# A change to a kernel

A Trainium2 kernel in raw Bass. Each change is traced through the code before it is run; then its result is given, and at the end why.

## The inputs

From the reference program:

~~~python
kernel_name = 'mk_seq_postln_d1_jaxref_r8_549e9b'
_drawn_inputs = setup_inputs
def setup_inputs(seed: int=0):
    np.random.seed(seed)
    _w = jnp.asarray
    def _L0_attn_setup():
        import jax, jax.numpy as jnp
        import numpy as np
        HEAD_NUM = 16
        NEG_BIG = 1000000.0
        key = jax.random.key(seed)
        ks = jax.random.split(key, 5)
        E = 128
        B, S = (1, 512)
        x = jax.random.normal(ks[0], (B, S, E), dtype=jnp.float32)
        W1 = jax.random.normal(ks[1], (E, 3 * E), dtype=jnp.float32) * (1.0 / np.sqrt(E))
        b1 = jax.random.normal(ks[2], (3 * E,), dtype=jnp.float32) * 0.02
        Wp = jax.random.normal(ks[3], (E, E), dtype=jnp.float32) * (1.0 / np.sqrt(E))
        bp = jax.random.normal(ks[4], (E,), dtype=jnp.float32) * 0.02
        return {'x': x, 'W1': W1, 'b1': b1, 'Wp': Wp, 'bp': bp}
    _L0_attn_in = _L0_attn_setup()
    def _L0_ffn_setup():
        import jax, jax.numpy as jnp
        import numpy as np
        DIM = 128
        def _reference_tuple_inner(x, W_r, W_k, W_v, mu_r, mu_k):
            B, T, C = x.shape
            x_prev = jnp.concatenate([jnp.zeros((B, 1, C), x.dtype), x[:, :-1, :]], axis=1)
            xr = mu_r * x + (1.0 - mu_r) * x_prev
            xk = mu_k * x + (1.0 - mu_k) * x_prev
            r = jax.nn.sigmoid(jnp.einsum('btc,dc->btd', xr, W_r))
            k = jnp.einsum('btc,dc->btd', xk, W_k)
            k_act = jnp.square(jax.nn.relu(k))
            out = r * jnp.einsum('btc,dc->btd', k_act, W_v)
            new_state = x[:, -1, :]
            return (out, new_state)
        key = jax.random.key(seed)
        ks = jax.random.split(key, 6)
        B, T, C = (8, 256, DIM)
        x = jax.random.normal(ks[0], (B, T, C), dtype=jnp.float32)
        s = 1.0 / np.sqrt(C)
        W_r = jax.random.uniform(ks[1], (C, C), jnp.float32, -s, s)
        W_k = jax.random.uniform(ks[2], (C, C), jnp.float32, -s, s)
        W_v = jax.random.uniform(ks[3], (C, C), jnp.float32, -s, s)
        mu_r = jax.random.uniform(ks[4], (C,), jnp.float32)
        mu_k = jax.random.uniform(ks[5], (C,), jnp.float32)
        return {'x': x, 'W_r': W_r, 'W_k': W_k, 'W_v': W_v, 'mu_r': mu_r, 'mu_k': mu_k}
    _L0_ffn_in = _L0_ffn_setup()
    _d = {'L0_attn_x': _L0_attn_in['x'], 'L0_attn_W1': _L0_attn_in['W1'], 'L0_attn_b1': _L0_attn_in['b1'], 'L0_attn_Wp': _L0_attn_in['Wp'], 'L0_attn_bp': _L0_attn_in['bp'], 'L0_ffn_W_r': _L0_ffn_in['W_r'], 'L0_ffn_W_k': _L0_ffn_in['W_k'], 'L0_ffn_W_v': _L0_ffn_in['W_v'], 'L0_ffn_mu_r': _L0_ffn_in['mu_r'], 'L0_ffn_mu_k': _L0_ffn_in['mu_k']}
    _x0 = _d['L0_attn_x']
    _d['L0_attn_x'] = jax.random.normal(jax.random.fold_in(jax.random.key(seed), 1), (16, 512, 128), dtype=_x0.dtype)
    del _x0
    return _d
def setup_inputs(seed=0):
    import zlib
    import numpy as np
    out = dict(_drawn_inputs(seed))
    spreads = {}
    factors = {'L0_attn_b1': 3.065, 'L0_attn_bp': 2.784, 'L0_ffn_W_r': 3.182, 'L0_ffn_mu_r': 6.298}
    for name, (base, spread) in spreads.items():
        noise = np.random.default_rng([zlib.crc32(name.encode()), seed]).standard_normal(out[name].shape)
        drawn = base * np.exp(spread * noise) if base else spread * noise
        out[name] = jnp.asarray(drawn.astype(out[name].dtype))
    for name, factor in factors.items():
        out[name] = (out[name] * factor).astype(out[name].dtype)
    return out
~~~

## The kernel

This version passes the check below. Parts that the changes do not touch are left out, as marked.

~~~python
from contextlib import ExitStack
import concourse.bass as bass
from concourse import mybir
F32 = mybir.dt.float32
BF16 = mybir.dt.bfloat16
ACT = mybir.ActivationFunctionType
ALU = mybir.AluOpType
AX_X = mybir.AxisListType.X
P = 128
BATCH, SEQ, E = 16, 512, 128
HEADS, DH = 16, 8
PAIRS = HEADS // 2
BLK = 64
NBLK = SEQ // BLK
TT = SEQ // P
CHUNKS = NBLK // 2 + 1
GROUPS = 2 * CHUNKS
QUARTET = 4
TERMS = 6 * DH
MROWS = 2
LEADING = 3 * DH
PARTS = 3
# ... lines 23 to 40 stand in the diff
def active(stage, b):
    return not is_static(b) or 0 <= b + OFFSET[stage] < BATCH
def before(stage, b):
    n = b + OFFSET[stage]
    return min(max(n, 0), BATCH) if is_static(b) else n
def spare_before(b, name=None):
    n = 0
    for stage in ("A", "S", "T", "D", "E"):
        uses = sum(s == stage for s, _ in SPARE_USES.values())
        n = n + uses * before(stage, b)
    for _, (stage, use) in sorted(SPARE_USES.items()):
        if use == name:
            break
# ... lines 54 to 59 stand in the diff
    return [(NBLK - 1 - c, 0, BLK * (NBLK - c)), (c - 1, BLK * (NBLK - c), BLK * c)]
def exp_chunk(c):
# ... lines 62 to 64 left out
def block_program(nc, x, W1, b1, Wp, bp, Wr, Wk, Wv, mu_r, mu_k, consts, out):
    with ExitStack() as ctx:
        def sb(name, shape, dt=F32):
            return ctx.enter_context(nc.sbuf_tensor(name, shape, dt))
        def ps(name, shape):
            return ctx.enter_context(nc.psum_tensor(name, shape, F32))
        def sem(name):
# ... lines 72 to 97 stand in the diff
        rowmax = sb("rowmax", [P, 2, PAIRS, NBLK])
        negmax = sb("negmax", [QUARTET * NBLK, P])
# ... lines 100 to 107 stand in the diff
        stats = sb("stats", [P, 2, TT, 6])
# ... lines 109 to 114 stand in the diff
        scaled = sb("scaled", [P, 2, SEQ])
# ... lines 116 to 123 stand in the diff
        result = sb("result", [P, TT, E])
        tps = ps("tps", [P, 2, SEQ])
        sps = ps("sps", [P, 2, 2, SEQ])
        ops = ps("ops", [P, SEQ])
        spare = ps("spare", [P, SEQ])
# ... lines 129 to 135 stand in the diff
        setup_act = sem("setup_act")
        setup_dve = sem("setup_dve")
        armed = sem("armed")
        xa_in = sem("xa_in")
        xres_in = sem("xres_in")
# ... lines 141 to 151 stand in the diff
        max_high = sem("max_high")
        max_split = sem("max_split")
# ... lines 154 to 157 left out
        masked_first = sem("masked_first")
        masked = sem("masked")
# ... lines 160 to 171 stand in the diff
        scaled_done = sem("scaled_done")
# ... lines 173 to 186 stand in the diff
            if is_static(value):
                if value > 0:
                    eng.wait_ge(semaphore, value)
            else:
                value = eng.to_reg(value)
# ... lines 192 to 197 stand in the diff
            with eng.Fori(LOOP_FROM, LOOP_TO, 2) as b:
                step(b, LOOP_FROM % 2)
# ... lines 200 to 203 left out
        @block.sync
        def _(sp):
# ... lines 206 to 211 stand in the diff
                (mus[:, 0:1], mu_r.rearrange("(n o) -> n o", o=1)),
# ... lines 213 to 224 stand in the diff
                    for qk_i, operand, order in ((0, qop, (0, 0, 1)), (1, kop, (2, 1, 2))):
                        src = d_parts[par, qk_i, hh, prs]
                        for i, part in enumerate(order):
                            sp.dma_start(operand[r + DH * i:r + DH * i + DH, par, prs, :],
# ... lines 229 to 235 stand in the diff
                wait(sp, max_out, 16 * (count + 1))
                for hh in range(2):
                    r = BLK * hh + TERMS
                    sp.dma_start(qop[r:r + MROWS, par, QUARTET * half:QUARTET * half + QUARTET, :],
                                 d_max[half, :, hh].rearrange("i r q -> i (r q)")).then_inc(max_in[half], 16)
            def step(b, par):
                other = 1 - par
                if active("S", b):
# ... lines 244 to 262 stand in the diff
                    sp.dma_start(xa[:, other], x[b + OFFSET["X"]].rearrange("(t p) e -> p t e", p=P)).then_inc(xa_in, 16)
                if active("D", b):
# ... lines 265 to 304 stand in the diff
                return nc.tensor.transpose(spare[0:QUARTET * NBLK, 0:P], src, ident)
            def tokens_by_weights(tokensT, weights):
                for t in range(TT):
                    last = nc.tensor.matmul(spare[:, P * t:P * t + P], tokensT[:, P * t:P * t + P], weights,
                                            start=True, stop=True)
                return last
            def spare_use(b, par, g, place):
# ... lines 312 to 314 left out
                wait(pe, spare_read, spare_before(b, use))
                if use == "xT":
                    wait(pe, xa_in, 16 * (before("A", b) + 1))
# ... lines 318 to 326 stand in the diff
                elif use == "max1":
                    wait(pe, s_reduced, 2 * GROUPS * (before("T", b) + 1))
                    last = rowmax_transpose(par, 1)
# ... lines 330 to 346 stand in the diff
                elif use == "gate":
                    last = tokens_by_weights(mixed[:, 0], wffT[:, 0, :])
# ... lines 349 to 351 left out
                last.then_inc(spare_written, 1)
            def t_chunk(b, par, g, i):
                n = 4 * GROUPS * before("T", b) + 4 * g + i
                half, c = divmod(g, CHUNKS)
                if c == 0 and i == 0:
                    wait(pe, max_in[half], 32 * (before("T", b) + 1))
# ... lines 358 to 366 left out
            def s_chunk(b, par, g, i):
                n = 2 * GROUPS * before("S", b) + 2 * g + i
                half, c = divmod(g, CHUNKS)
                if c == 0 and i == 0:
                    wait(pe, ops_in[half], 256 * (before("S", b) + 1))
                wait(pe, s_reduced, n - 1)
                for k in range(2):
# ... lines 374 to 381 left out
                                             skip_group_check=True)
                    for j, (a, off, w) in enumerate(blocks):
# ... lines 384 to 395 stand in the diff
                    for t in range(QUARTET):
                        last = nc.tensor.matmul(ops[32 * t:32 * t + 32, BLK * a:SEQ],
                                                vop[:, par, a, :, :, QUARTET * half + t].rearrange("k s d -> k (s d)"),
                                                probs[:, g % 2, t, off:off + w],
                                                start=c == 0, stop=c == CHUNKS - 1, skip_group_check=True)
                last.then_inc(pv_done, 1)
            def step(b, par):
                for g in range(GROUPS):
# ... lines 404 to 410 left out
                        t_chunk(b, par, g, 2)
                        t_chunk(b, par, g, 3)
# ... lines 413 to 435 stand in the diff
                    m = 2 * n + (0 if use == "max0" else 1)
# ... lines 437 to 447 stand in the diff
                    wait(act, mixed_done, 2 * n)
                    ins = nc.scalar.copy(hT[:, 1:SEQ + 1], spare[:])
                elif use == "key":
# ... lines 451 to 458 stand in the diff
                half, c = divmod(g, CHUNKS)
                if i == 0:
                    wait(act, pv_done, GROUPS * n + g - 1)
                wait(act, t_done, 4 * GROUPS * n + 4 * g + i + 1)
# ... lines 463 to 490 stand in the diff
            dve.wait_ge(vop_cleared, 1)
            for par in range(2):
# ... lines 493 to 499 stand in the diff
                order = "c (h p d) -> c h p d" if i < 2 else "c (h d p) -> c h p d"
                nc.vector.tensor_copy(
# ... lines 502 to 512 stand in the diff
                half, c = divmod(g, CHUNKS)
# ... lines 514 to 517 left out
                last.then_inc(s_reduced, 1)
            def layer_norm_moments(src, i, n, ready, value, done_stats, done_moments):
                wait(dve, ready, value)
                for t in range(TT):
                    last = nc.vector.bn_stats(out=stats[:, i, t, :], in_=src[:, t, :])
                last.then_inc(done_stats, 1)
# ... lines 524 to 526 left out
                last.then_inc(done_moments, 1)
            def spare_use(b, par, g, place):
                stage, use = SPARE_USES.get((g, place), (None, None))
                if stage is None or not active(stage, b):
# ... lines 531 to 546 stand in the diff
                    wait(dve, spare_written, written)
# ... lines 548 to 582 stand in the diff
            nc.gpsimd.memset(vop[:], 0.0).then_inc(vop_cleared, 1)
            pool.wait_ge(armed, 1)
            def mask_group(b, g):
                n = before("T", b)
                wait(pool, exp_done, 4 * GROUPS * n + 4 * g + 4)
                for hh in range(2):
                    if hh == 1:
                        wait(pool, masked_first, GROUPS * n + g + 1)
                    for _, off, _ in exp_chunk(g % CHUNKS):
                        v = probs[0:BLK * (hh + 1), g % 2, :, off:off + BLK]
# ... lines 593 to 638 stand in the diff
                        .then_inc(mixed_done, 1)
            def step(b, par):
# ... lines 641 to 663 stand in the diff
                        n = before("D", b)
# ... lines 665 to 686 stand in the diff
INPUTS = ["L0_attn_x", "L0_attn_W1", "L0_attn_b1", "L0_attn_Wp", "L0_attn_bp",
# ... lines 688 to 700 left out
~~~

## The check

Each version is built for the chip and then run in the instruction-level simulator with its race detector on. The run must end, and the outputs must be finite and agree with the reference within bounds. A version can fail by a data race, a semaphore race, a deadlock, NaN or inf, wrong values, a read of memory that it has not written, or a refusal by the build. The simulator fills memory that was never written with NaN and refuses most reads of bytes that still belong to an earlier tile. The race detector takes semaphore waits and drains, with what follows from them, as order. Queue order serves between TensorE's matmuls and transposes, except in the row-tile case below; on another engine it does not order a compute instruction's write after an earlier compute instruction's read, whatever the distance. It also counts as data races, when nothing orders them, two engines on one PSUM bank and 32-partition quadrant, reads included; two matmuls from different row tiles of one tiling mode into one bank and quadrant; and two Pool instructions in which different Q7 cores both read or both write the same 16 partitions, the cores being counted from each operand's start partition. A wait on an engine's compute instruction covers its earlier compute instructions. Most reads of SBUF or PSUM bytes last written under another tensor's name are refused, padding included.

## Change 1, to the kernel above

~~~diff
--- before.py
+++ after.py
@@ -23,18 +23,18 @@
 EPS = 1e-5
 MASKED = -1e30
 SCALE = DH ** -0.5
-C_IDENT, C_SUMS, C_DUP, C_MASK, C_END = 0, 128, 256, 384, 448
+C_IDENT, C_DUP, C_MASK, C_END = 0, 128, 256, 320
 OFFSET = {"X": 3, "A": 2, "S": 1, "T": 0, "D": -1, "E": -2}
 FIRST_STEP, LOOP_FROM, LOOP_TO, LAST_STEP = -3, 2, 12, 17
 SPARE_USES = {
-    (0, 0): ("T", "max1"), (0, 1): ("A", "xT"),
-    (1, 0): ("A", "q"), (1, 1): ("A", "k"),
-    (2, 0): ("E", "key"), (2, 1): ("D", "sums0"),
-    (3, 0): ("E", "gate"), (3, 1): ("D", "sums1"),
-    (4, 0): ("E", "value"), (4, 1): ("A", "v"),
-    (5, 0): ("S", "max0"),
-    (6, 0): ("D", "project"),
-    (8, 0): ("D", "hT"),
+    (0, 0): ("A", "xT"), (0, 1): ("A", "q"),
+    (1, 0): ("T", "max1"), (1, 1): ("A", "k"),
+    (2, 0): ("E", "hT"), (2, 1): ("D", "sums0"),
+    (3, 0): ("D", "sums1"), (3, 1): ("S", "v"),
+    (4, 0): ("E", "key"), (4, 1): ("E", "gate"),
+    (5, 0): ("D", "attnT"), (5, 1): ("S", "max0"),
+    (6, 0): ("E", "value"),
+    (7, 0): ("D", "project"),
 }
 def is_static(b):
     return isinstance(b, int)
@@ -54,6 +54,9 @@
         if name is not None and active(stage, b):
             n = n + 1
     return n
+def last_use(b, name):
+    stage = next(s for s, use in SPARE_USES.values() if use == name)
+    return spare_before(b - 1, name) + (1 if active(stage, b - 1) else 0)
 def max_chunk(c):
     if c == 0 or c == CHUNKS - 1:
         return [(NBLK - 1 - c, 0, BLK * (NBLK - c))]
@@ -72,26 +75,24 @@
             return ctx.enter_context(nc.semaphore(name))
         cst = sb("cst", [P, C_END])
         ident = cst[:, C_IDENT:C_IDENT + P]
-        sums_sel = cst[:, C_SUMS:C_SUMS + P]
         dup = sb("dup", [BLK, P], BF16)
         qmask = sb("qmask", [BLK, BLK], BF16)
         w1 = sb("w1", [E, 3 * E])
         w1p = sb("w1p", [E, 3, E])
         wff = sb("wff", [E, 3, E])
         wffT = sb("wffT", [E, 3, E])
-        wpp = sb("wpp", [P, 2, E])
+        wp = sb("wp", [E, E])
         rows = sb("rows", [1, 4 * E])
         rowsp = sb("rowsp", [1, 3, E])
         ones = sb("ones", [1, P])
-        bias = sb("bias", [P, 3 * E])
+        bias = sb("bias", [P, 2 * E])
+        vcol = sb("vcol", [E, 1])
         mus = sb("mus", [P, 2])
         half_power = sb("half_power", [P, TT])
         xa = sb("xa", [P, 2, TT, E])
-        xT = sb("xT", [P, SEQ])
-        qk = sb("qk", [P, 2, SEQ])
+        xT = sb("xT", [P, 2, SEQ])
         qk_rest = sb("qk_rest", [P, 2, SEQ])
         qk_parts = sb("qk_parts", [P, 2 * PARTS, SEQ], BF16)
-        vnat = sb("vnat", [P, TT, 2, DH * PAIRS])
         qop = sb("qop", [P, 2, PAIRS, SEQ], BF16)
         kop = sb("kop", [P, 2, PAIRS, SEQ], BF16)
         vop = sb("vop", [P, 2, NBLK, 4, DH, PAIRS])
@@ -100,8 +101,9 @@
         negmax_parts = sb("negmax_parts", [QUARTET * NBLK, MROWS, P], BF16)
         probs = sb("probs", [P, 2, QUARTET, SEQ])
         osum = sb("osum", [P, 2, SEQ])
-        inv = sb("inv", [P, 2, SEQ])
-        attn = sb("attn", [P, 2, SEQ])
+        inv = sb("inv", [P, 2, TT, QUARTET, 2])
+        attn = sb("attn", [P, TT, HEADS, DH])
+        attnT = sb("attnT", [E, SEQ])
         xres = sb("xres", [P, TT, E])
         xbias = sb("xbias", [P, TT, E])
         y = sb("y", [P, TT, E])
@@ -109,6 +111,7 @@
         moments = sb("moments", [P, 2, TT, 2])
         vareps = sb("vareps", [P, 2, TT])
         rstd = sb("rstd", [P, 2, TT])
+        shift = sb("shift", [P, 2, TT])
         h = sb("h", [P, 2, TT, E])
         hT = sb("hT", [P, SEQ + 1])
         step_d = sb("step_d", [P, SEQ])
@@ -116,8 +119,6 @@
         mixed = sb("mixed", [P, 2, SEQ])
         krelu = sb("krelu", [P, SEQ])
         ksq = sb("ksq", [P, SEQ])
-        egate = sb("egate", [P, SEQ])
-        egate1 = sb("egate1", [P, SEQ])
         gate = sb("gate", [P, SEQ])
         gated = sb("gated", [P, SEQ])
         z = sb("z", [P, TT, E])
@@ -129,7 +130,6 @@
         d_parts = nc.dram_tensor("d_parts", (2, 2, 2, PAIRS, DH, PARTS, SEQ), BF16, kind="Internal").ap()
         d_max = nc.dram_tensor("d_max", (2, MROWS, 2, QUARTET * NBLK, BLK), BF16, kind="Internal").ap()
         weights_in = sem("weights_in")
-        wpp_cleared = sem("wpp_cleared")
         kop_cleared = sem("kop_cleared")
         vop_cleared = sem("vop_cleared")
         setup_pe = sem("setup_pe")
@@ -141,11 +141,10 @@
         spare_written = sem("spare_written")
         spare_read = sem("spare_read")
         qk_split = sem("qk_split")
-        split_step = sem("split_step")
-        qk_copied = sem("qk_copied")
+        qk_high = sem("qk_high")
+        qk_middle = sem("qk_middle")
         parts_out = sem("parts_out")
         ops_in = [sem("ops_in0"), sem("ops_in1")]
-        vop_in = sem("vop_in")
         s_done = sem("s_done")
         s_reduced = sem("s_reduced")
         max_copied = sem("max_copied")
@@ -160,12 +159,12 @@
         pv_done = sem("pv_done")
         o_copied = sem("o_copied")
         inv_done = sem("inv_done")
-        attn_done = sem("attn_done")
         xbias_done = sem("xbias_done")
         stats_done = sem("stats_done")
         moments_done = sem("moments_done")
         vareps_done = sem("vareps_done")
         rstd_done = sem("rstd_done")
+        shift_done = sem("shift_done")
         h_done = sem("h_done")
         hT_copied = sem("hT_copied")
         step_done = sem("step_done")
@@ -173,14 +172,12 @@
         mixed_done = sem("mixed_done")
         krelu_done = sem("krelu_done")
         ksq_done = sem("ksq_done")
-        egate_done = sem("egate_done")
-        egate1_done = sem("egate1_done")
-        gate_done = sem("gate_done")
         z_done = sem("z_done")
         stats2_done = sem("stats2_done")
         moments2_done = sem("moments2_done")
         vareps2_done = sem("vareps2_done")
         rstd2_done = sem("rstd2_done")
+        shift2_done = sem("shift2_done")
         result_done = sem("result_done")
         stored = sem("stored")
         def wait(eng, semaphore, value, alone=True):
@@ -192,6 +189,8 @@
                 if alone:
                     eng.wait_ge(armed, 1)
                 eng.wait_ge(semaphore, value)
+        def part(i, t):
+            return qk_parts[:, t if i == 0 else 2 * PARTS - 1 - t, :]
         def run_steps(eng, step):
             for b in range(FIRST_STEP, LOOP_FROM):
                 step(b, b % 2)
@@ -206,6 +205,7 @@
             for dst, src in (
                 (cst[:], consts),
                 (w1[:], W1),
+                (wp[:], Wp),
                 (wff[:, 0, :], Wr), (wff[:, 1, :], Wk), (wff[:, 2, :], Wv),
                 (rows[:, 0:3 * E], b1.rearrange("(o n) -> o n", o=1)),
                 (rows[:, 3 * E:], bp.rearrange("(o n) -> o n", o=1)),
@@ -213,12 +213,7 @@
                 (mus[:, 1:2], mu_k.rearrange("(n o) -> n o", o=1)),
             ):
                 sp.dma_start(dst, src).then_inc(weights_in, 16)
-            sp.wait_ge(wpp_cleared, 1)
-            for half in range(2):
-                for t in range(QUARTET):
-                    r = (half * QUARTET + t) * 2 * DH
-                    sp.dma_start(wpp[32 * t:32 * t + 2 * DH, half, :], Wp[r:r + 2 * DH, :]).then_inc(weights_in, 16)
-            def load_operands(n, batch, par, half):
+            def load_operands(par, half):
                 prs = slice(QUARTET * half, QUARTET * half + QUARTET)
                 for hh in range(2):
                     r = BLK * hh
@@ -229,7 +224,7 @@
                                          src[:, :, part, :].rearrange("p d n -> d p n")).then_inc(ops_in[half], 16)
                         sp.dma_start(operand[r + LEADING:r + TERMS, par, prs, :],
                                      src.rearrange("p d t n -> (d t) p n")).then_inc(ops_in[half], 16)
-            def load_max(b, stage, par, half, count):
+            def load_max(par, half, count):
                 wait(sp, max_split, count + 1)
                 sp.dma_start(d_max[half].rearrange("i h r q -> r i h q"),
                              negmax_parts[:].rearrange("r i (h q) -> r i h q", h=2)).then_inc(max_out, 16)
@@ -244,19 +239,9 @@
                     wait(sp, parts_out, 16 * before("A", b))
                     wait(sp, t_done, 4 * GROUPS * before("T", b))
                     wait(sp, s_done, 2 * GROUPS * before("S", b))
-                    load_operands(b, None, other, 1)
+                    load_operands(other, 1)
                 if active("T", b):
-                    load_max(b, "T", par, 1, 2 * before("T", b) + 1)
-                if active("S", b):
-                    wait(sp, pv_done, GROUPS * before("T", b) + (1 if active("T", b) else 0))
-                    wait(sp, spare_read, spare_before(b))
-                    wait(sp, vop_in, 64 * before("S", b))
-                    for half in range(2):
-                        for hh in range(2):
-                            sp.dma_start(
-                                vop[BLK * hh:BLK * hh + BLK, other, :, hh].rearrange(
-                                    "k (t two) d p -> k two t (d p)", two=2)[:, half],
-                                vnat[BLK * half:BLK * half + BLK, :, hh, :]).then_inc(vop_in, 16)
+                    load_max(par, 1, 2 * before("T", b) + 1)
                 if active("X", b):
                     wait(sp, spare_written, spare_before(b, "xT") + 1 if active("A", b) else spare_before(b))
                     wait(sp, xa_in, 16 * before("X", b))
@@ -265,40 +250,41 @@
                     wait(sp, xbias_done, before("D", b))
                     sp.dma_start(xres[:], x[b + OFFSET["D"]].rearrange("(t p) e -> p t e", p=P)).then_inc(xres_in, 16)
                 if active("A", b):
-                    wait(sp, qk_split, before("A", b) + 1)
+                    wait(sp, qk_split, 2 * (before("A", b) + 1))
                     wait(sp, ops_in[0], 256 * before("A", b))
                     wait(sp, ops_in[1], 256 * before("S", b))
                     sp.dma_start(d_parts[par].rearrange("k h p d t n -> (h p d) k t n"),
                                  qk_parts[:].rearrange("r (k t) n -> r k t n", k=2)).then_inc(parts_out, 16)
                 if active("S", b):
-                    load_max(b, "S", other, 0, 2 * before("S", b))
+                    load_max(other, 0, 2 * before("S", b))
                 if active("A", b):
                     wait(sp, parts_out, 16 * (before("A", b) + 1))
                     if active("T", b):
                         wait(sp, t_done, 4 * GROUPS * before("T", b) + 4 * CHUNKS)
                     if active("S", b):
                         wait(sp, s_done, 2 * GROUPS * before("S", b) + GROUPS)
-                    load_operands(b, None, par, 0)
+                    load_operands(par, 0)
                 if active("E", b):
                     wait(sp, result_done, before("E", b) + 1)
                     sp.dma_start(out[b + OFFSET["E"]].rearrange("(t p) e -> p t e", p=P), result[:]).then_inc(stored, 16)
             sp.wait_ge(kop_cleared, 1)
-            sp.wait_ge(vop_cleared, 2)
             run_steps(sp, step)
             sp.wait_ge(stored, 16 * BATCH)
         @block.tensor
         def _(pe):
-            pe.wait_ge(weights_in, 16 * 17)
+            pe.wait_ge(weights_in, 16 * 10)
             for i in range(3):
                 last = nc.tensor.transpose(spare[:, E * i:E * i + E], wff[:, i, :], ident)
             last.then_inc(setup_pe, 1)
             pe.wait_ge(setup_act, 1)
             pe.wait_ge(setup_dve, 1)
-            for i in range(2):
-                nc.tensor.matmul(spare[:, i:i + 1], rowsp[:, i, :], ones[:, 0:1], start=True, stop=True)
-            nc.tensor.matmul(spare[:, E:2 * E], ones[:], rowsp[:, 2, :], start=True, stop=True)
-            nc.tensor.matmul(spare[:, 2 * E:3 * E], ones[:], rows[:, 3 * E:], start=True, stop=True).then_inc(setup_pe, 1)
+            for i in range(3):
+                last = nc.tensor.matmul(spare[:, i:i + 1], rowsp[:, i, :], ones[:, 0:1], start=True, stop=True)
+            last.then_inc(setup_pe, 1)
             pe.wait_ge(setup_act, 2)
+            nc.tensor.matmul(spare[:, E:2 * E], ones[:], rows[:, 3 * E:], start=True, stop=False)
+            nc.tensor.matmul(spare[:, E:2 * E], vcol[:].to_broadcast([E, P]), wp[:], start=False, stop=True)\
+                .then_inc(setup_pe, 1)
             pe.wait_ge(armed, 1)
             def rowmax_transpose(par, half):
                 src = rowmax[:, par, QUARTET * half:QUARTET * half + QUARTET, :].rearrange("p a b -> p (a b)")
@@ -318,9 +304,14 @@
                     for t in range(TT):
                         last = nc.tensor.transpose(spare[:, P * t:P * t + P], xa[:, par, t, :], ident)
                 elif use in ("q", "k"):
-                    last = nc.tensor.matmul(spare[:], w1p[:, "qk".index(use), :], xT[:], start=True, stop=True)
+                    last = nc.tensor.matmul(spare[:], w1p[:, "qk".index(use), :], xT[:, par], start=True, stop=True)
                 elif use == "v":
-                    last = tokens_by_weights(xT, w1p[:, 2, :])
+                    for a in range(NBLK):
+                        for hh in range(2):
+                            last = nc.tensor.matmul(
+                                spare[BLK * hh:BLK * hh + BLK, BLK * a:BLK * a + BLK],
+                                xT[:, 1 - par, BLK * a:BLK * a + BLK], w1p[:, 2, BLK * hh:BLK * hh + BLK],
+                                start=True, stop=True)
                 elif use == "max0":
                     wait(pe, s_reduced, 2 * GROUPS * before("S", b) + GROUPS)
                     last = rowmax_transpose(1 - par, 0)
@@ -330,17 +321,18 @@
                 elif use in ("sums0", "sums1"):
                     half = int(use[-1])
                     wait(pe, o_copied, 2 * before("D", b) + half + 1)
-                    last = nc.tensor.matmul(spare[:], sums_sel, osum[:, half, :], start=True, stop=True)
+                    for t in range(TT):
+                        last = nc.tensor.transpose(spare[:, P * t:P * t + P], osum[:, half, P * t:P * t + P], ident)
+                elif use == "attnT":
+                    for t in range(TT):
+                        last = nc.tensor.transpose(spare[:, P * t:P * t + P],
+                                                   attn[:, t].rearrange("q h d -> q (h d)"), ident)
                 elif use == "project":
-                    wait(pe, attn_done, 2 * (before("D", b) + 1))
+                    last = tokens_by_weights(attnT, wp[:])
+                elif use == "hT":
+                    wait(pe, h_done, before("E", b) + 1)
                     for t in range(TT):
-                        for half in range(2):
-                            last = nc.tensor.matmul(spare[:, P * t:P * t + P], attn[:, half, P * t:P * t + P],
-                                                    wpp[:, half, :], start=half == 0, stop=half == 1)
-                elif use == "hT":
-                    wait(pe, h_done, before("D", b) + 1)
-                    for t in range(TT):
-                        last = nc.tensor.transpose(spare[:, P * t:P * t + P], h[:, 1 - par, t, :], ident)
+                        last = nc.tensor.transpose(spare[:, P * t:P * t + P], h[:, par, t, :], ident)
                 elif use == "key":
                     wait(pe, mixed_done, 2 * (before("E", b) + 1))
                     last = nc.tensor.matmul(spare[:], wffT[:, 1, :], mixed[:, 1, :], start=True, stop=True)
@@ -384,12 +376,12 @@
                         last = nc.tensor.matmul(sps[:, i, k, off + w - BLK:off + w], dup[:], qmask[:],
                                                 start=False, stop=j == len(blocks) - 1, skip_group_check=True)
                 last.then_inc(s_done, 1)
-            def pv(entries, par, g):
+            def pv(b, entries, par, g):
                 half, c = divmod(g, CHUNKS)
                 if c == 0:
                     wait(pe, o_copied, 2 * entries + half)
                     if half == 0:
-                        wait(pe, vop_in, 64 * (entries + 1))
+                        wait(pe, spare_read, last_use(b, "v"))
                 wait(pe, masked, GROUPS * entries + g + 1)
                 blocks = exp_chunk(c)
                 for a, off, w in blocks:
@@ -413,23 +405,26 @@
                     if active("S", b):
                         s_chunk(b, 1 - par, g, 1)
                     if g == 0 and active("D", b):
-                        pv(before("D", b), 1 - par, GROUPS - 1)
+                        pv(b, before("D", b), 1 - par, GROUPS - 1)
                     elif g > 0 and active("T", b):
-                        pv(before("T", b), par, g - 1)
+                        pv(b, before("T", b), par, g - 1)
                     spare_use(b, par, g, 1)
             run_steps(pe, step)
         @block.scalar
         def _(act):
             act.wait_ge(setup_pe, 1)
-            nc.scalar.copy(wffT[:].rearrange("p a b -> p (a b)"), spare[:, 0:3 * E]).then_inc(setup_act, 1)
+            nc.scalar.copy(wffT[:, 0:2].rearrange("p a b -> p (a b)"), spare[:, 0:2 * E])
+            nc.scalar.activation(wffT[:, 2, :], spare[:, 2 * E:3 * E], ACT.Copy, scale=0.5).then_inc(setup_act, 1)
             act.wait_ge(setup_pe, 2)
             nc.scalar.copy(bias[:, 0:2], spare[:, 0:2])
-            nc.scalar.copy(bias[:, E:3 * E], spare[:, E:3 * E]).then_inc(setup_act, 1)
-            act.wait_ge(setup_act, 2)
+            nc.scalar.copy(vcol[:], spare[:, 2:3]).then_inc(setup_act, 1)
+            act.wait_ge(setup_pe, 3)
+            nc.scalar.copy(bias[:, E:2 * E], spare[:, E:2 * E]).then_inc(setup_act, 1)
+            act.wait_ge(setup_act, 3)
             act.wait_ge(armed, 1)
             def spare_use(b, par, g, place):
                 stage, use = SPARE_USES.get((g, place), (None, None))
-                if stage is None or not active(stage, b) or use in ("v", "sums0", "sums1", "project", "value"):
+                if stage is None or not active(stage, b) or use in ("sums0", "sums1", "project", "value"):
                     return
                 n = before(stage, b)
                 if use in ("max0", "max1"):
@@ -437,11 +432,21 @@
                     wait(act, max_split, m)
                 wait(act, spare_written, spare_before(b, use) + 1)
                 if use == "xT":
-                    ins = nc.scalar.copy(xT[:], spare[:])
+                    ins = nc.scalar.copy(xT[:, par], spare[:])
+                elif use == "v":
+                    wait(act, pv_done, GROUPS * before("T", b))
+                    for hh in range(2):
+                        r = slice(BLK * hh, BLK * hh + BLK)
+                        ins = nc.scalar.copy(vop[r, 1 - par, :, hh].rearrange("k a d p -> k a (d p)"),
+                                             spare[r].rearrange("k (a r) -> k a r", a=NBLK))
+                elif use == "attnT":
+                    ins = nc.scalar.copy(attnT[:], spare[:])
                 elif use in ("q", "k"):
                     i = "qk".index(use)
-                    wait(act, qk_split, n)
-                    ins = nc.scalar.activation(qk[:, i, :], spare[:], ACT.Identity, bias=bias[:, i:i + 1])
+                    wait(act, parts_out, 16 * n)
+                    nc.scalar.activation(part(i, 0), spare[:], ACT.Identity, bias=bias[:, i:i + 1])\
+                        .then_inc(qk_high, 1)
+                    return
                 elif use in ("max0", "max1"):
                     ins = nc.scalar.activation(negmax[:], spare[0:QUARTET * NBLK, 0:P], ACT.Copy, scale=-1.0)
                 elif use == "hT":
@@ -451,8 +456,7 @@
                     wait(act, ksq_done, n)
                     ins = nc.scalar.activation(krelu[:], spare[:], ACT.Relu)
                 elif use == "gate":
-                    wait(act, egate1_done, n)
-                    ins = nc.scalar.activation(egate[:], spare[:], ACT.Exp, scale=-1.0)
+                    ins = nc.scalar.activation(gate[:], spare[:], ACT.Tanh, scale=0.5)
                 ins.then_inc(spare_read, 1)
             def exp_chunk_of(b, g, i):
                 n = before("T", b)
@@ -463,28 +467,54 @@
                 w = SEQ if c < CHUNKS - 1 else SEQ // 2
                 nc.scalar.activation(probs[:, g % 2, i, 0:w], tps[:, i % 2, 0:w], ACT.Exp, scale=SCALE)\
                     .then_inc(exp_done, 1)
-            def copy_o(n, half):
-                wait(act, attn_done, 2 * n + half - 1)
+            def copy_o(n, half, taken):
+                wait(act, spare_written, taken)
                 wait(act, pv_done, GROUPS * n + CHUNKS * (half + 1))
                 nc.scalar.copy(osum[:, half, :], ops[:]).then_inc(o_copied, 1)
+            def split_middle(b, i):
+                n = 2 * before("A", b) + i
+                wait(act, spare_read, spare_before(b, "qk"[i]) + 1)
+                nc.scalar.copy(part(i, 1), qk_rest[:, i, :]).then_inc(qk_middle, 1)
+            def normalise(i, n, src, dst, done_shift, done):
+                wait(act, done_shift, n + 1)
+                for t in range(TT):
+                    last = nc.scalar.activation(dst[:, t, :], src[:, t, :], ACT.Identity,
+                                                bias=shift[:, i, t:t + 1], scale=rstd[:, i, t:t + 1])
+                last.then_inc(done, 1)
+            def scale_steps(n):
+                wait(act, step_done, n + 1)
+                wait(act, mixed_done, 2 * n)
+                for i in range(2):
+                    nc.scalar.activation(scaled[:, i, :], step_d[:], ACT.Copy, scale=mus[:, i:i + 1])\
+                        .then_inc(scaled_done, 1)
             def step(b, par):
                 for g in range(GROUPS):
                     if active("T", b):
                         exp_chunk_of(b, g, 0)
                         exp_chunk_of(b, g, 1)
                     spare_use(b, par, g, 0)
+                    if g == 8 and active("E", b):
+                        n = before("E", b)
+                        wait(act, stored, 16 * n)
+                        normalise(1, n, z, result, shift2_done, result_done)
                     if active("T", b):
                         exp_chunk_of(b, g, 2)
                         exp_chunk_of(b, g, 3)
                     if g == 0 and active("D", b):
-                        copy_o(before("D", b), 1)
+                        copy_o(before("D", b), 1, last_use(b, "sums1"))
                     if g == CHUNKS and active("T", b):
-                        copy_o(before("T", b), 0)
+                        copy_o(before("T", b), 0, last_use(b + 1, "sums0"))
                     spare_use(b, par, g, 1)
+                    if g in (1, 2) and active("A", b):
+                        split_middle(b, g - 1)
+                    if g == 3 and active("E", b):
+                        scale_steps(before("E", b))
+                    if g == 9 and active("D", b):
+                        wait(act, z_done, before("E", b))
+                        normalise(0, before("D", b), y, h[:, 1 - par], shift_done, h_done)
             run_steps(act, step)
         @block.vector
         def _(dve):
-            nc.vector.memset(wpp[:], 0.0).then_inc(wpp_cleared, 1)
             nc.vector.memset(ones[:], 1.0)
             nc.vector.memset(kop[:], 1.0).then_inc(kop_cleared, 1)
             nc.vector.memset(hT[:, 0:1], 0.0)
@@ -493,7 +523,7 @@
                 for hh in range(2):
                     last = nc.vector.memset(vop[BLK * hh:BLK * hh + BLK, par, :, 2 + hh], 1.0)
             last.then_inc(vop_cleared, 1)
-            dve.wait_ge(weights_in, 16 * 17)
+            dve.wait_ge(weights_in, 16 * 10)
             nc.vector.tensor_copy(dup[:], cst[0:BLK, C_DUP:C_DUP + P])
             nc.vector.tensor_copy(qmask[:], cst[0:BLK, C_MASK:C_MASK + BLK])
             for i in range(3):
@@ -502,11 +532,11 @@
                     w1p[:, i, :].rearrange(order, h=2, d=DH),
                     w1[:].rearrange("c (p h i d) -> c i h p d", h=2, i=3, d=DH)[:, i])
                 last = nc.vector.tensor_copy(
-                    rowsp[:, i, :].rearrange(order, h=2, d=DH),
+                    rowsp[:, i, :].rearrange(order if i < 2 else "c (p h d) -> c h p d", h=2, d=DH),
                     rows[:, 0:3 * E].rearrange("c (p h i d) -> c i h p d", h=2, i=3, d=DH)[:, i])
             last.then_inc(setup_dve, 1)
             dve.wait_ge(setup_dve, 1)
-            dve.wait_ge(setup_act, 2)
+            dve.wait_ge(setup_act, 3)
             nc.vector.memset(half_power[:], -0.5).then_inc(armed, 1)
             def reduce_chunk(b, par, g, i):
                 n = 2 * GROUPS * before("S", b) + 2 * g + i
@@ -531,16 +561,23 @@
                     return
                 n = before(stage, b)
                 written = spare_before(b, use) + 1
-                if use == "v":
-                    wait(dve, vop_in, 64 * before("S", b) + (64 if active("S", b) else 0))
-                    wait(dve, spare_written, written)
-                    nc.vector.tensor_tensor(
-                        vnat[:].rearrange("p t h r -> p t (h r)"), spare[:].rearrange("p (t r) -> p t r", t=TT),
-                        bias[:, E:2 * E].unsqueeze(1).to_broadcast([P, TT, E]), ALU.add).then_inc(spare_read, 1)
+                if use in ("q", "k"):
+                    i = "qk".index(use)
+                    wait(dve, qk_high, 2 * n + i + 1)
+                    wait(dve, qk_split, 2 * (n - 1) + i + 1)
+                    nc.vector.scalar_tensor_tensor(qk_rest[:, i, :], spare[:], bias[:, i:i + 1], part(i, 0),
+                                                   ALU.add, ALU.subtract).then_inc(spare_read, 1)
                 elif use in ("sums0", "sums1"):
                     half = int(use[-1])
                     wait(dve, spare_written, written)
-                    nc.vector.reciprocal(inv[:, half, :], spare[:]).then_inc(spare_read, 1)
+                    tiles = spare[:].rearrange("q (t r s h d) -> q s t r h d", t=TT, r=QUARTET, s=2, h=2)
+                    nc.vector.reciprocal(inv[:, half], tiles[:, 1, :, :, :, 0]).then_inc(inv_done, 1)
+                    wait(dve, inv_done, 2 * n + half + 1)
+                    for t in range(TT):
+                        last = nc.vector.tensor_tensor(
+                            attn[:, t, DH * half:DH * half + DH].rearrange("q (r h) d -> q r h d", h=2),
+                            tiles[:, 0, t], inv[:, half, t].unsqueeze(3).to_broadcast([P, QUARTET, 2, DH]), ALU.mult)
+                    last.then_inc(spare_read, 1)
                 elif use == "project":
                     wait(dve, xbias_done, n + 1)
                     wait(dve, h_done, n)
@@ -548,35 +585,31 @@
                     nc.vector.tensor_tensor(y[:].rearrange("p t e -> p (t e)"), spare[:],
                                             xbias[:].rearrange("p t e -> p (t e)"), ALU.add).then_inc(spare_read, 1)
                 elif use == "value":
-                    wait(dve, gate_done, n + 1)
                     wait(dve, z_done, n)
                     wait(dve, spare_written, written)
-                    nc.vector.tensor_tensor(gated[:], spare[:], gate[:], ALU.mult).then_inc(spare_read, 1)
-            def divide(b, half):
-                n = before("D", b)
-                wait(dve, spare_read, spare_before(b, f"sums{half}") + 1)
-                nc.vector.tensor_tensor(attn[:, half, :], osum[:, half, :], inv[:, half, :], ALU.mult)\
-                    .then_inc(attn_done, 1)
+                    nc.vector.scalar_tensor_tensor(gated[:], gate[:], 1.0, spare[:], ALU.add, ALU.mult)\
+                        .then_inc(spare_read, 1)
+            def shift_by_mean(i, n, done_rstd, done):
+                wait(dve, done_rstd, n + 1)
+                nc.vector.scalar_tensor_tensor(shift[:, i, :], moments[:, i, :, 0], -1.0, rstd[:, i, :],
+                                               ALU.mult, ALU.mult).then_inc(done, 1)
             def step(b, par):
                 for g in range(GROUPS):
                     if active("S", b):
                         reduce_chunk(b, 1 - par, g, 0)
-                    if g in (3, 4) and active("D", b):
-                        divide(b, g - 3)
-                    if g == 6 and active("E", b):
+                    if g == 7 and active("E", b):
                         layer_norm_moments(z, 1, before("E", b), z_done, before("E", b) + 1, stats2_done, moments2_done)
-                    if g == 7 and active("D", b):
+                    if g == 8 and active("D", b):
                         layer_norm_moments(y, 0, before("D", b), spare_read, spare_before(b, "project") + 1,
                                            stats_done, moments_done)
-                    if g == 4 and active("E", b):
-                        n = before("E", b)
-                        wait(dve, z_done, n)
-                        wait(dve, egate1_done, n + 1)
-                        nc.vector.reciprocal(gate[:], egate1[:]).then_inc(gate_done, 1)
+                    if g == 8 and active("E", b):
+                        shift_by_mean(1, before("E", b), rstd2_done, shift2_done)
                     spare_use(b, par, g, 0)
                     if active("S", b):
                         reduce_chunk(b, 1 - par, g, 1)
                     spare_use(b, par, g, 1)
+                    if g == 9 and active("D", b):
+                        shift_by_mean(0, before("D", b), rstd_done, shift_done)
             run_steps(dve, step)
         @block.gpsimd
         def _(pool):
@@ -593,46 +626,28 @@
                         last = nc.gpsimd.affine_select(out=v, in_=v, compare_op=ALU.is_ge, fill=0.0, base=BLK * hh,
                                                        pattern=[[0, QUARTET], [1, BLK]], channel_multiplier=-1)
                     last.then_inc((masked_first, masked)[hh], 1)
-            def split_qk(b, i):
-                n = before("A", b)
-                part = lambda t: qk_parts[:, t:2 * PARTS - t:2 * PARTS - 1 - 2 * t, :]
-                if i == 0:
-                    wait(pool, spare_read, spare_before(b, "k") + 1)
-                    wait(pool, parts_out, 16 * n)
-                    nc.gpsimd.tensor_copy(part(0), qk[:]).then_inc(split_step, 1)
-                    return
-                wait(pool, split_step, 3 * n + i)
-                if i == 1:
-                    nc.gpsimd.tensor_tensor(qk_rest[:], qk[:], part(0), ALU.subtract).then_inc(split_step, 1)
-                elif i == 2:
-                    nc.gpsimd.tensor_copy(part(1), qk_rest[:]).then_inc(split_step, 1)
-                else:
-                    nc.gpsimd.tensor_tensor(part(2), qk_rest[:], part(1), ALU.subtract).then_inc(qk_split, 1)
+            def split_low(b, i):
+                wait(pool, qk_middle, 2 * before("A", b) + i + 1)
+                nc.gpsimd.tensor_tensor(part(i, 2), qk_rest[:, i, :], part(i, 1), ALU.subtract).then_inc(qk_split, 1)
             def split_max(n, b, use):
                 wait(pool, spare_read, spare_before(b, use) + 1)
                 wait(pool, max_out, 16 * n)
-                nc.gpsimd.tensor_copy(negmax_parts[:, 0, :], negmax[:]).then_inc(max_high, 1)
+                nc.gpsimd.tensor_scalar(negmax_parts[:, 0, :], negmax[:], 1.0, 0.0, ALU.mult, ALU.add).then_inc(max_high, 1)
                 wait(pool, max_high, n + 1)
                 nc.gpsimd.tensor_tensor(negmax_parts[:, 1, :], negmax[:], negmax_parts[:, 0, :], ALU.subtract)\
                     .then_inc(max_split, 1)
-            def normalise(i, n, src, dst, done_moments, done_eps, done_rstd, done):
+            def inverse_deviation(i, n, done_moments, done_eps, done_rstd):
                 wait(pool, done_moments, n + 1)
                 nc.gpsimd.tensor_scalar(vareps[:, i, :], moments[:, i, :, 1], EPS, None, ALU.add).then_inc(done_eps, 1)
                 wait(pool, done_eps, n + 1)
                 nc.gpsimd.tensor_tensor(rstd[:, i, :], vareps[:, i, :], half_power[:], ALU.pow).then_inc(done_rstd, 1)
-                wait(pool, done_rstd, n + 1)
-                for t in range(TT):
-                    last = nc.gpsimd.tensor_scalar(dst[:, t, :], src[:, t, :], moments[:, i, t, 0:1],
-                                                   rstd[:, i, t:t + 1], ALU.subtract, ALU.mult)
-                last.then_inc(done, 1)
-            def mix(b):
-                n = before("D", b)
-                wait(pool, spare_read, spare_before(b, "hT") + 1)
-                nc.gpsimd.tensor_tensor(step_d[:], hT[:, 1:SEQ + 1], hT[:, 0:SEQ], ALU.subtract).then_inc(step_done, 1)
-                wait(pool, step_done, n + 1)
-                for i in range(2):
-                    nc.gpsimd.tensor_scalar(scaled[:, i, :], step_d[:], mus[:, i:i + 1], None, ALU.mult)\
-                        .then_inc(scaled_done, 1)
+            def mix(b, part_of_it):
+                n = before("E", b)
+                if part_of_it == "step":
+                    wait(pool, spare_read, spare_before(b, "hT") + 1)
+                    nc.gpsimd.tensor_tensor(step_d[:], hT[:, 1:SEQ + 1], hT[:, 0:SEQ], ALU.subtract)\
+                        .then_inc(step_done, 1)
+                    return
                 for i in range(2):
                     wait(pool, scaled_done, 2 * n + i + 1)
                     nc.gpsimd.tensor_tensor(mixed[:, i, :], scaled[:, i, :], hT[:, 0:SEQ], ALU.add)\
@@ -641,23 +656,18 @@
                 for g in range(GROUPS):
                     if active("T", b):
                         mask_group(b, g)
-                    if g == 0 and active("T", b):
+                    if g == 1 and active("T", b):
                         split_max(2 * before("T", b) + 1, b, "max1")
                     if g == 2 and active("E", b):
+                        mix(b, "step")
+                    if g == 3 and active("E", b):
+                        mix(b, "sum")
+                    if g == 4 and active("E", b):
                         n = before("E", b)
                         wait(pool, spare_read, spare_before(b, "key") + 1)
                         nc.gpsimd.tensor_tensor(ksq[:], krelu[:], krelu[:], ALU.mult).then_inc(ksq_done, 1)
-                    if g == 3 and active("E", b):
-                        n = before("E", b)
-                        wait(pool, spare_read, spare_before(b, "gate") + 1)
-                        nc.gpsimd.tensor_scalar(egate1[:], egate[:], 1.0, None, ALU.add).then_inc(egate1_done, 1)
-                    if g in (2, 3, 4, 5) and active("A", b):
-                        split_qk(b, g - 2)
-                    if g == 4 and active("E", b):
-                        n = before("E", b)
-                        wait(pool, spare_read, spare_before(b, "value") + 1)
-                        nc.gpsimd.tensor_tensor(z[:].rearrange("p t e -> p (t e)"), gated[:],
-                                                h[:, par].rearrange("p t e -> p (t e)"), ALU.add).then_inc(z_done, 1)
+                    if g in (2, 3) and active("A", b):
+                        split_low(b, g - 2)
                     if g == 5 and active("S", b):
                         split_max(2 * before("S", b), b, "max0")
                     if g == 5 and active("D", b):
@@ -665,22 +675,22 @@
                         wait(pool, xres_in, 16 * (n + 1))
                         wait(pool, h_done, n)
                         nc.gpsimd.tensor_tensor(xbias[:], xres[:],
-                                                bias[:, 2 * E:3 * E].unsqueeze(1).to_broadcast([P, TT, E]),
+                                                bias[:, E:2 * E].unsqueeze(1).to_broadcast([P, TT, E]),
                                                 ALU.add).then_inc(xbias_done, 1)
                     if g == 6 and active("E", b):
                         n = before("E", b)
-                        wait(pool, stored, 16 * n)
-                        normalise(1, n, z, result, moments2_done, vareps2_done, rstd2_done, result_done)
-                    if g == 7 and active("D", b):
-                        normalise(0, before("D", b), y, h[:, 1 - par], moments_done, vareps_done, rstd_done, h_done)
+                        wait(pool, spare_read, spare_before(b, "value") + 1)
+                        wait(pool, result_done, n)
+                        nc.gpsimd.tensor_tensor(z[:].rearrange("p t e -> p (t e)"), gated[:],
+                                                h[:, par].rearrange("p t e -> p (t e)"), ALU.add).then_inc(z_done, 1)
+                    if g == 7 and active("E", b):
+                        inverse_deviation(1, before("E", b), moments2_done, vareps2_done, rstd2_done)
                     if g == 8 and active("D", b):
-                        mix(b)
+                        inverse_deviation(0, before("D", b), moments_done, vareps_done, rstd_done)
             run_steps(pool, step)
 def shape_constants(np):
     c = np.zeros((P, C_END), np.float32)
     c[:, C_IDENT:C_IDENT + P] = np.eye(P)
-    for r in range(P):
-        c[r + 2 * DH if r % 32 < 2 * DH else r, C_SUMS + r] = 1.0
     c[0:BLK, C_DUP:C_DUP + P] = np.tile(np.eye(BLK), (1, 2))
     c[0:BLK, C_MASK:C_MASK + BLK] = np.triu(np.full((BLK, BLK), MASKED), 1)
     return c
~~~

### Trace

**Step 1. Hunks.**
- Constants: `C_SUMS` goes, `C_END` is 320. `SPARE_USES` is redrawn: A 3 uses, S 2, T 1, D 4, E 4, 14 in all.
- `last_use` is new.
- Buffers: `wp`, `vcol`, `attnT`, `shift` and a double `xT` arrive; `qk`, `vnat`, `wpp`, `egate` and `egate1` go; `inv` and `attn` are reshaped.
- Semaphores: `qk_high`, `qk_middle`, `shift_done`, `shift2_done` arrive; `vop_in`, `attn_done`, `gate_done` and others go.
- SP: `Wp` is one DMA; the `vop` loads and the `vop_cleared` wait go.
- PE: setup bias matmuls, v into 64x64 blocks, sums as transposes, attnT, hT in E.
- ACT: v, high and middle parts, Tanh, both normalisations, scaled steps.
- DVE: q/k rest, division from PSUM, shifts. Pool: low parts, z at g=6, inverse deviations.

**Step 2. Setup.** The DMAs are cst, w1, wp, three wff, two rows, two mus: 10, matching `weights_in, 16 * 10`. `setup_pe` rises to 1 (transposes), 2 (three columns), 3 (bias row). ACT answers with `setup_act` 1, 2, 3. The matmul reading `vcol` follows `pe.wait_ge(setup_act, 2)`, carried by the vcol copy. The group is K=1 with start, then K=128 without; both begin at row 0, so they are not different row tiles of one mode. DVE raises `armed` after `setup_act, 3`, and PE waits for it before reusing spare.

**Step 3. The v bias fold.** `rowsp[:, 2]` uses `(p h d)`, the natural head order, so vcol matches the rows of `wp`. Softmax rows sum to one, so bp + b_v·Wp is right. `xbias` now reads `bias[:, E:2 * E]`, which that copy writes.

**Step 4. Does each spare use raise `spare_read` once?** xT, v, max, attnT, hT, key and gate: ACT. For q and k ACT returns after raising `qk_high`, and DVE raises it. sums0, sums1, project, value: DVE. That makes 14 per full step, and PE waits `spare_before(b, use)` before each write. ACT and DVE both read spare for q, but DVE waits `qk_high, 2 * n + i + 1`, so they do not overlap in the bank.

**Step 5. `last_use` in the loop.** Non-static counts are not clamped. At b=2, `before("E", b - 1)` is -1, where the true count is 0. For "sums1", E contributes -4, plus 1 for hT, which is counted as active: the target is 3 too low. Does osum get overwritten early? In step 2 ACT has already passed the `spare_written` wait of xT at (0,0), above every use of step 1. For "v" the target is also 3 low, but PE at g=1 has passed the `spare_read` waits of step 2's xT, q and max1. From b=3 on the value is exact, and the static steps clamp. The slack exposes nothing.

**Step 6. vop.** S at step b writes `vop[:, 1 - par]` after `pv_done, GROUPS * before("T", b)`, so batch b-1, the last user of that half, is finished; its last pv is issued at g=0. T at step b+1 reads the same half after `spare_read`. ACT's later copy covers the earlier one. Zeros and ones precede `armed`, so the lost `vop_cleared` wait is replaced. Row 64·hh+k, block a, columns (d p) agree with w1p's `(h d p)`. The v outputs start at partitions 0 and 64, with K=128.

**Step 7. xT.** A at step b writes `xT[:, par]`; S at b+1 reads `xT[:, 1 - par]`, the same buffer. The rewrite at b+2 waits on `spare_written`, behind that read in PE order.

**Step 8. Parts.** `part(0,t)` is t and `part(1,t)` is 5-t, the old slice. ACT waits `parts_out, 16 * n`; the middle part follows DVE's `spare_read`; the low part follows `qk_middle`. DVE rewrites `qk_rest` for n, i after `qk_split` 2n+i-1, exactly the earlier low part of that i. SP stores after `2 * (n+1)`.

**Step 9. Division.** Spare columns are t·128 + r·32 + s·16 + h·8 + d, 512 in all. `tiles[:, 1, :, :, :, 0]` is [P,4,4,2], the shape of `inv[:, half]`. Heads 8·half+2r+h match `attn`. The read of inv waits for `inv_done` 2n+half+1. Only one tensor input is in PSUM. attnT then holds natural features by tokens, and `wp` completes the projection. Overwriting attn follows PE's earlier transpose through later spare_written waits.

**Step 10. Layer norms.** Shift is -mean·rstd, and ACT computes rstd·x+shift. y waits `h_done, n`, which also covers stats, moments, rstd and shift of n-1. z waits `result_done, n`, which does the same for index 1. `h[:, 1 - par]` is rewritten after `z_done, before("E", b)`, the z of step b-1; its hT transpose is covered by `spare_written`. E reads `h[:, par]`, written by D one step earlier.

**Step 11. Mix and gate.** step_d, scaled, mixed: `step_done` n+1, `scaled_done` 2n+i+1, `mixed_done` 2(n+1) for key; gate comes behind key. Pool rewrites step_d after its own earlier `scaled_done` waits. (1+tanh(r/2))·(0.5·Wv k) equals sigmoid(r)·Wv k, and Tanh takes scale 0.5. The gate rewrite follows DVE's value read via `spare_read`, PE and ACT's next `spare_written`.

**Step 12. Can the new order deadlock?** g=1: Pool waits for max1, copied by ACT at (1,0). SP's `load_max` then supplies `max_in[1]` for g=5. g=3: Pool's sum needs ACT's scale after v; v needs DVE's sums1; none needs Pool's g=3. g=5: Pool waits max0, ACT first needs pv 4, which needs Pool's finished g=4 mask. g=8: ACT before exp 2 needs `shift2_done`; DVE needs s_chunk(8,0), project, and Pool's g=7; PE's s_chunk position at place 0 is left out, but `s_chunk(..., 1)` is behind t_chunk 3, and chunk 0 is not among the lines printed after it. g=9: DVE's shift waits for Pool's g=8, whose exps are complete once ACT leaves g=8. No cycle appears.

**Step 13. rowmax.** The waits in reduce_chunk are left out. max1 moved to (1,0), but DVE's later k or sums waits in that step follow max1's transpose through `spare_written`, so the next step's reduces are ordered.

**Step 14. Operand forms.** `vcol[:].to_broadcast([E, P])` is a stationary operand of step 0, and ACT.Copy takes a [P,1] scale. The Trainium skill's ScalarE page allows per-partition pointer operands for scale; on a zero-step stationary operand the Trainium skill does not say, a small residual risk. SBUF use falls.

**Step 15. Weighing.** No fault is found. The riskiest access is ACT's write of vop beside PE's reads, closed by `wait(act, pv_done, GROUPS * before("T", b))` and PE's `last_use(b, "v")` wait. The forecast is a pass, with remaining doubt over the hidden lines and the broadcast weight.

Verdict before the run: it passes the check (chance of passing: 85 in 100).

### Result

The version passed the check.

## Why change 1 passed

A near version failed with a data race:

~~~text
PsumBankConflict: PSUM bank conflict (core 0): Activation READ(spare) and the earlier PE WRITE(spare) both use PSUM bank 7, partitions 0-31, and nothing orders them: the earlier instruction is PE instruction #12 and engine Activation is only synchronized with PE instructions through #8.
Prior Instruction I-700 :  PE Matmult out=[dt.float32@spare_set+384:[[512, 128], [1, 128]]] in=[dt.float32@cst_set:[[320, 128], [1, 128]], dt.float32@xa_set+384:[[1024, 128], [1, 128]]] start_tensor_calc=True stop_tensor_calc=True is_transpose=True tile_size=(128, 128) tile_position=(0, 0)  update:S[spare_written]++1
[cut]
~~~

From that version to this one (the hunks that bear on the fault; 9 others are left out):

~~~diff
--- before.py
+++ after.py
@@ -539,9 +533,9 @@
                     w1[:].rearrange("c (p h i d) -> c i h p d", h=2, i=3, d=DH)[:, i])
                 last = nc.vector.tensor_copy(
-                    rowsp[:, i, :].rearrange(order, h=2, d=DH),
+                    rowsp[:, i, :].rearrange(order if i < 2 else "c (p h d) -> c h p d", h=2, d=DH),
                     rows[:, 0:3 * E].rearrange("c (p h i d) -> c i h p d", h=2, i=3, d=DH)[:, i])
             last.then_inc(setup_dve, 1)
             dve.wait_ge(setup_dve, 1)
-            dve.wait_ge(setup_act, 2)
+            dve.wait_ge(setup_act, 3)
             nc.vector.memset(half_power[:], -0.5).then_inc(armed, 1)
             def reduce_chunk(b, par, g, i):
~~~

The easiest place to break is the hand-over of `spare` from setup to the steps. PE writes the bias row into `spare[:, E:2 * E]`, and ACT copies it out only after `act.wait_ge(setup_pe, 3)`, raising `setup_act` to 3.

The first step use is `xT`, which overwrites the whole bank. Its `spare_read` target is 0, so `wait` emits nothing. Its `xa_in` wait follows a DMA and not ACT, so only `pe.wait_ge(armed, 1)` orders it behind ACT's last setup read, and `armed` is raised by DVE after `dve.wait_ge(setup_act, 3)`. That line orders ACT's third copy before the transposes.

The near version has `dve.wait_ge(setup_act, 2)`. `armed` can then rise before the third copy has read. The printed setup issues 3 transposes, 3 column matmuls and 2 bias matmuls, 8 in all, so the four `xT` transposes are #9 to #12. The message names #12, reading `xa_set+384` and writing `spare_set+384`, with ACT synchronized only through #8, the last bias matmul. The ACT read is not named; it is likely the `bias[:, E:2 * E]` copy. The rule, from the check and the message, counts two engines on one PSUM bank and partition quadrant without order as a race. The PSUM page of the Trainium skill gives such an overlap as a hardware error.

The same hunk also corrects the order of `rowsp` for v. With the old order the folded bias would probably be permuted; not run.

The trace in hindsight. The forecast was right. Step 2 decided it: "DVE raises `armed` after `setup_act, 3`, and PE waits for it before reusing spare". Step 3 closed the other half of that hunk. Step 15 ranked the `vop` write as riskiest, while the near run points to setup.

Step 12 holds in "ACT first needs pv 4, which needs Pool's finished g=4 mask": max0 is at (5, 1), and PE issues it behind `pv(b, before("T", b), par, g - 1)` with g=5. ACT's own `pv_done` wait in `exp_chunk_of` at g=5 asks only for a count of 4, groups 0 to 3; the one in `copy_o` at g=5, ahead of max0, asks for 5, group 4 included. No cycle follows.

Steps 12 and 13 rested partly on left-out lines. The pass settles in the simulator that no deadlock arises and that the build accepts the broadcast stationary operand of step 14; it settles nothing about the chip.

To carry over. When a change adds a setup stage that reads a shared PSUM bank, check that the one-time gate before the bank's first reuse waits for the new last read, since the first use has a zero counter target and no wait of its own on the bank's last reader.
